# A change to a kernel

A Trainium2 kernel in raw Bass. Each change is traced through the code before it is run; then its result is given, and at the end why.

## The inputs

From the reference program:

~~~python
kernel_name = 'mk_xattn_seq_d1_seqx_r4_8f152c'
~~~

The reference program's inputs, by name, type and shape:

~~~text
x: float32 [8, 512, 256]
ctx_1024: float32 [8, 512, 256]
L0_xattn_scorer_logits: float32 [1, 512]
L0_xattn_ln1_g: float32 [256]
L0_xattn_ln1_b: float32 [256]
L0_xattn_c_attn_w: float32 [256, 768]
L0_xattn_c_attn_b: float32 [768]
L0_xattn_attn_proj_w: float32 [256, 256]
L0_xattn_attn_proj_b: float32 [256]
L0_xattn_lnx_g: float32 [256]
L0_xattn_lnx_b: float32 [256]
L0_xattn_q_attn_w: float32 [256, 256]
L0_xattn_q_attn_b: float32 [256]
L0_xattn_x_kv_w: float32 [256, 512]
L0_xattn_x_kv_b: float32 [512]
L0_xattn_x_proj_w: float32 [256, 256]
L0_xattn_x_proj_b: float32 [256]
L0_xattn_ln2_g: float32 [256]
L0_xattn_ln2_b: float32 [256]
L0_xattn_fc_w: float32 [256, 1024]
L0_xattn_fc_b: float32 [1024]
L0_xattn_mlp_proj_w: float32 [1024, 256]
L0_xattn_mlp_proj_b: float32 [256]
~~~

## The kernel

This version passes the check below. Parts that the changes do not touch are left out, as marked.

~~~python
from contextlib import ExitStack
import numpy as np
import concourse.bass as bass
from concourse import mybir
F32 = mybir.dt.float32
BF16 = mybir.dt.bfloat16
ACT = mybir.ActivationFunctionType
ALU = mybir.AluOpType
AX = mybir.AxisListType
P = 128
NB, T, H = 8, 512, 256
NH = 16
HD = H // NH
INNER = 4 * H
EPS = 1e-5
SCALE = HD ** -0.5
TB = T // P
HC = H // P
FC = INNER // P
GH = 4
NG = NH // GH
HP = NH // HC
VW = HD + 1
VROW = NH * VW + (32 - VW)
NEG = -3.0e38
STACK = 6 * HD
LAST = {"self": 0, "cross": 2}
KMAX = {"self": STACK, "cross": STACK + 3}
KALL = {kind: KMAX[kind] + 2 for kind in KMAX}
PARTS = {"q": (0, 1, 0, 1, 2, 0), "k": (0, 0, 1, 1, 0, 2)}
PAIRS = FC // 2
GELU_CUBIC = 0.044715
TP = 2
COLS = {}
# ... lines 35 to 37 left out
NCOL = sum(n for _, n in COLS.values())
ROWS = ("v1", "proj1", "v2", "proj2", "mlp")
TILES = 3
GT = GH * TILES
BEATS = NG * GT
LEAD = GT + 6
PV_AT, ON_AT, MT_AFTER = {4: (0, 1), 7: (2, 3)}, 10, 2
BEAT = ("M", "S", "PV", "MT", "ON", "plan")
MAX_BANKS, EXP_BANKS = 3, 2
PLAN = {
    "X": """0:dq2 9:dk2 1:L1 2:ma.3 4:m.3 8:v2.0 9:v2.1 11:t1.0 12:ta2.0 13:ta2.1 14:t1.1 15:p2.0
            17:p2.1 18:R2 19:q1.0 22:q1.1 24:k1.0 26:k1.1 26:t2.0 27:t2.1 31:f.0 33:u.0 33:f.1 35:u.1
            35:f.2 36:G.0 38:y.0 38:u.2 38:f.3 39:R3 41:u.3 41:f.4 42:G.1 43:u.4 43:f.5 44:y.1 46:u.5
            46:f.6 46:G.2""",
    "Y": """0:dq1 9:dk1 0:u.6 0:y.2 0:f.7 0:dR 2:u.7 3:G.3 5:y.3 4:R1 8:v1.0 8:v1.1 11:tc.0 12:ta1.0
            14:tc.1 14:ta1.1 16:p1.0 17:p1.1 20:k2.0 21:k2.1 22:ma.0 24:m.0 26:tx.0 27:tx.1 29:q2.0
            32:q2.1 35:ma.1 37:m.1 43:ma.2 45:m.2""",
}
UNUSUAL = {
    ("Y", 0): """0:dq1 0:dk1 0:dR 8:v1.0 9:v1.1""",
    ("X", 1): """0:tc.0< 0:tc.1< 0:R1< 0:ta1.0< 2:ta1.1< 4:p1.0< 5:p1.1< 7:k2.0< 9:k2.1< 12:v2.0 14:v2.1
            16:tx.0< 17:tx.1< 19:q2.0< 21:q2.1< 21:dq2 21:dk2 20:L1 22:R2 27:t1.0 28:t1.1 30:q1.0
            33:q1.1 36:k1.0 39:k1.1""",
    ("X", NB): """0:dq2 0:dk2 2:ma.3 4:m.3 8:v2.0 9:v2.1 12:ta2.0 13:ta2.1 15:p2.0 17:p2.1 18:R2 34:t2.0
            35:t2.1 37:f.0 39:u.0 39:f.1 42:u.1 42:f.2 42:G.0 45:y.0 45:u.2 45:f.3 46:R3""",
    ("Y", NB): """0:u.3 0:f.4 1:G.1 3:y.1 4:u.4 4:f.5 7:u.5 7:f.6 8:G.2 9:u.6 9:f.7 10:y.2 10:u.7 11:G.3
            11:y.3 13:ma.0 15:m.0 19:ma.1 21:m.1 25:ma.2 27:m.2 31:ma.3 33:m.3""",
    ("X", NB + 1): """12:ta2.0 12:ta2.1 12:p2.0 12:p2.1 12:t2.0 12:t2.1 12:f.0 12:f.1 12:u.0 12:u.1 12:f.2 12:G.0
            12:R3 12:u.2 12:f.3 12:y.0 12:u.3 12:G.1 12:f.4 12:u.4 12:y.1 12:f.5 12:u.5 12:G.2 12:f.6
            12:y.2 12:u.6 12:f.7 12:u.7""",
    ("Y", NB + 1): """0:G.3 0:y.3 0:ma.0 0:m.0 0:ma.1 0:m.1 0:ma.2 0:m.2 0:ma.3 2:m.3""",
}
OFFSET = {"L1": 1, "t1": 1, "q1": 1, "k1": 1, "v1": 1, "dq1": 1, "dk1": 1,
          "tc": 0, "k2": 0, "ta1": 0, "dR": 0, "R1": 0, "p1": 0, "tx": 0, "q2": 0,
          "v2": -1, "R2": -1, "R3": -2, "dq2": -1, "dk2": -1,
          "ta2": -2, "p2": -2, "t2": -2, "f": -2, "u": -2, "G": -2, "y": -2, "ma": -2, "m": -2}
FIRST, END = -1, NB + 2
def planned(slot, like, i):
    beats = [[] for _ in range(BEATS)]
    for word in UNUSUAL.get((slot, like), PLAN[slot]).split():
        beat, _, names = word.partition(":")
        for name in names.split(","):
            off = -1 if name.endswith("<") else 0
            name, _, part = name.rstrip("<").partition(".")
            off += OFFSET[name]
            if name in ("ma", "m") and part == "3" and slot == "X":
                off -= 1
            if 0 <= like + off < NB:
                beats[int(beat)].append((name, int(part or 0), like + off, i + off))
    return beats
def other(name):
    return name[0] + ("2" if name[1] == "1" else "1")
class Attn:
    def __init__(self, kind, like, i):
        off = 0 if kind == "self" else -1
        self.kind, self.like, self.b = kind, like + off, i + off
        if kind == "self":
            self.n = 0 if self.like == 0 else 2 * self.b - 1
        else:
            self.n = 2 * NB - 1 if self.like == NB - 1 else 2 * self.b + 2
def attention_of(slot, like, i):
    if slot == "X":
        return Attn("self", like, i) if 0 <= like < NB else None
    return Attn("cross", like, i) if 1 <= like <= NB else None
def items(like, i):
    slots = [("Y", like - 1, i - 1), ("X", like, i), ("Y", like, i), ("X", like + 1, i + 1)]
    around = [attention_of(*s) for s in slots]
    for s, slot in ((1, "X"), (2, "Y")):
        def fixed(name, position, part=None):
            at, tile = around[s + position // BEATS], position % BEATS
            if at is not None:
                yield name, tile if part is None else part, at.like, at.b, at, tile // GT
        plan = planned(slot, like, i)
        for beat in range(BEATS):
            for what in BEAT:
                if what in "MS":
                    yield from fixed(what, beat + (LEAD if what == "M" else 0))
                elif what == "PV" and beat % GT in PV_AT:
                    for kb in PV_AT[beat % GT]:
                        yield from fixed("PV", beat - beat % GT - GT, kb)
                elif what == "MT" and (beat + LEAD) % GT == MT_AFTER - 1:
                    yield from fixed("MT", beat + LEAD - GT)
                elif what == "ON" and beat % GT == ON_AT:
                    yield from fixed("ON", beat - GT)
                elif what == "plan":
                    for name, part, blike, b in plan[beat]:
                        yield name, part, blike, b, None, None
def is_dense(name):
    return name not in ("M", "S", "PV", "R1", "R2", "R3", "L1", "u", "G", "y", "ma", "dR", "dq1", "dk1", "dq2", "dk2")
# ... lines 127 to 134 left out
    def __init__(self, like):
        self.like, self.within = like, {}
    def after(self, name, part):
        for key in (name, f"{name}.{part}"):
            self.within[key] = self.within.get(key, 0) + 1
    def __call__(self, name):
        return STARTED[self.like].get(name, 0) + self.within.get(name, 0)
def ordered(like, i):
    seen = Seen(like)
    for item in items(like, i):
        yield item, seen
        seen.after(item[0], item[1])
MAX_TILES = ((3,), (2,), (1, 0))
EXP_TILES = ((0,), (1,), (2, 3))
def widths(kind):
    return [min(T, P * (q + 1) + LAST[kind]) for q in range(TB)]
def block_kernel(nc, x, ctx, logits, w_qkv, w_proj1, w_q2, w_kv2, w_proj2, w_fc, w_mlp, cols, rows, out):
    with ExitStack() as stack:
        def sb(name, shape, dt=F32):
            return stack.enter_context(nc.sbuf_tensor(name, shape, dt))
        def sem(name):
            return stack.enter_context(nc.semaphore(name))
        max_scores = stack.enter_context(nc.psum_tensor("max_scores", [P, MAX_BANKS, T], F32))
        scores = stack.enter_context(nc.psum_tensor("scores", [P, EXP_BANKS, T], F32))
        pv_out = stack.enter_context(nc.psum_tensor("pv_out", [P, T], F32))
        dense = stack.enter_context(nc.psum_tensor("dense", [P, 2, T], F32))
# ... lines 161 to 184 left out
        key_parts = inner[0:1, 3:5, :].bitcast(BF16).rearrange("p a (b t) -> p (a b) t", t=T)
        signs_both = inner[0:3, 5, :].bitcast(BF16)
        signs = {"minus": signs_both[:, 0:T], "plus": signs_both[:, T:2 * T]}
        parts = {s: sb(f"parts_{s}", [P, 3, HC, T], BF16) for s in "qk"}
        rest = {s: sb(f"rest_{s}", [P, HC, T]) for s in "qk"}
        gelu_temp = [normed[:].rearrange("p t h -> p (t h)").rearrange("p (c t) -> p c t", t=T), rest["q"][:], rest["k"][:]]
        gelu_temp.append(gelu_temp[0])
        q_stack = {k: sb(f"q_stack_{k}", [KALL[k], NH, T], BF16) for k in KALL}
        k_stack = {k: sb(f"k_stack_{k}", [KALL[k], NH, T], BF16) for k in KALL}
        v_ones = {k: sb(f"v_ones_{k}", [P, TB, VROW]) for k in KALL}
        row_max = sb("row_max", [P, 2, GH * TB])
        max_parts = sb("max_parts", [P, P], BF16)
        max_rows = sb("max_rows", [2 * GH * TB, P], BF16)
        WMAX = sum(widths("cross"))
# ... lines 199 to 210 left out
        consts_pool = sem("consts_pool")
        consts_dve = sem("consts_dve")
        const_rows_loaded = sem("const_rows_loaded")
        bias_rows_loaded = sem("bias_rows_loaded")
        x_loaded = sem("x_loaded")
        ctx_loaded = sem("ctx_loaded")
        resid_loaded = sem("resid_loaded")
        out_stored = sem("out_stored")
        stack_loaded = {n: sem(f"{n}_stacked") for n in ("q1", "k1", "q2", "k2")}
        max_loaded = sem("max_loaded")
        dense_made = sem("dense_made")
        max_scores_made = sem("max_scores_made")
        max_scores_read = sem("max_scores_read")
        scores_made = sem("scores_made")
# ... lines 225 to 233 left out
        turned = {n: sem(f"{n}_turned") for n in ("t1", "tc", "tx", "t2", "ta1", "ta2")}
# ... lines 235 to 238 left out
        v_ready = {n: sem(f"{n}_ready") for n in ("v1", "v2")}
        sum_ready = {n: sem(f"{n}_sum") for n in ("p1", "p2")}
# ... lines 241 to 246 left out
        resid_ready = {n: sem(f"{n}_added") for n in ("R1", "R2", "R3")}
        stats_ready = {n: sem(f"stats_{n}") for n in ("t1", "tx", "t2")}
        aggr_ready = {n: sem(f"aggr_{n}") for n in ("t1", "tx", "t2")}
        norm_step = {n: sem(f"norm_step_{n}") for n in ("t1", "tx", "t2")}
        norm_ready = {n: sem(f"norm_{n}") for n in ("t1", "tx", "t2")}
        gates_passed = sem("gates_passed")
        block = stack.enter_context(nc.Block())
        def wait(eng, sem_, value):
            if not (isinstance(value, int) and value <= 0):
                eng.wait_ge(sem_, value)
        def gate(eng, sem_, value):
            eng.wait_ge(sem_, value)
            eng.sem_inc(gates_passed, 1)
        def iterations(eng, body, after_first=None):
            for like in range(FIRST, END):
                body(like, like)
                if like == FIRST and after_first:
                    after_first()
# ... lines 265 to 281 left out
        def mask_of(kind, q):
            return mask[kind][:, 0:widths(kind)[q] - P * q]
        def prob_cols(kind):
            at, found = 0, []
            for k in range(TB):
                w = widths(kind)[TB - 1 - k]
                found.append((at, T - w, w))
                at += w
            return found
        @block.sync
        def _(sp):
            sp.dma_start(x_in[:], x[0].rearrange("(t p) h -> p t h", p=P)).then_inc(x_loaded, 16)
            sp.dma_start(col[:], cols).then_inc(params_loaded, 16)
            sp.dma_start(qkv_w[:], w_qkv.rearrange("(c p) n -> p c n", p=P)).then_inc(qkv_loaded, 16)
            sp.dma_start(row[:], rows.partition_broadcast(P)).then_inc(params_loaded, 16)
            sp.dma_start(key_bias[:], logits).then_inc(params_loaded, 16)
            for dst, src in ((proj1_w, w_proj1), (kv2_w, w_kv2), (q2_w, w_q2), (proj2_w, w_proj2),
                             (fc_w, w_fc), (mlp_w, w_mlp)):
                sp.dma_start(dst[:], src.rearrange("(c p) n -> p c n", p=P)).then_inc(weights_loaded, 16)
            sp.wait_ge(consts_pool, POOL_CONSTS)
            for dst, src in ((k_stack["self"][KMAX["self"]:KALL["self"], :, :], signs["minus"][0:2, :]),
                             (k_stack["cross"][KMAX["cross"]:KALL["cross"], :, :], signs["minus"][0:2, :]),
                             (q_stack["cross"][STACK:KMAX["cross"], :, :], signs["plus"][:])):
                sp.dma_start(dst, src.unsqueeze(1).to_broadcast([src.shape[0], NH, T])
                             ).then_inc(const_rows_loaded, 16)
            def key_bias_rows():
                sp.wait_ge(consts_dve, DVE_CONSTS)
                for r in range(3):
                    sp.dma_start(k_stack["cross"][STACK + r:STACK + r + 1, :, :],
                                 key_parts[0:1, r:r + 1, :].to_broadcast([1, NH, T])).then_inc(bias_rows_loaded, 16)
            def body(like, i):
                for (name, part, blike, b, at, g), seen in ordered(like, i):
                    if name == "dR":
                        wait(sp, resid_ready["R2"], seen("R2"))
                        sp.dma_start(hidden1[:], x[b].rearrange("(t p) h -> p t h", p=P)).then_inc(resid_loaded, 16)
                    if name == "tc" and part == HC - 1 and blike < NB - 1:
                        wait(sp, turned["tc"], (b + 1) * HC)
                        if blike + 2 < NB:
                            sp.dma_start(x_in[:], x[b + 2].rearrange("(t p) h -> p t h", p=P)).then_inc(x_loaded, 16)
                        else:
                            sp.dma_start(x_in[:], ctx[NB - 1].rearrange("(t p) h -> p t h", p=P)).then_inc(ctx_loaded, 16)
                    if name == "t1" and part == HC - 1:
                        wait(sp, turned["t1"], (b + 1) * HC)
                        if blike > 0:
                            sp.dma_start(x_in[:], ctx[b - 1].rearrange("(t p) h -> p t h", p=P)).then_inc(ctx_loaded, 16)
                        else:
                            sp.dma_start(x_in[:], x[1].rearrange("(t p) h -> p t h", p=P)).then_inc(x_loaded, 16)
                    if name in ("dq1", "dk1", "dq2", "dk2"):
                        name = name[1:]
                        kind = "self" if name[1] == "1" else "cross"
                        dst = (q_stack if name[0] == "q" else k_stack)[kind]
                        if kind == "cross":
                            sp.wait_ge(hi[name], (b + 1) * HC)
                        if blike > 0:
                            before = Attn(kind, blike - 1 + (kind == "cross"), b - 1 + (kind == "cross"))
                            wait(sp, scores_made, (before.n + 1) * BEATS)
                        src = parts[name[0]]
                        for p_, ready in ((0, hi), (1, mid), (2, lo)):
                            if ready is not hi or kind == "self":
                                sp.wait_ge(ready[name], (b + 1) * HC)
                            for r, which in enumerate(PARTS[name[0]]):
                                if which == p_:
                                    sp.dma_start(dst[r * HD:(r + 1) * HD, :, :],
                                                 src[:, p_].rearrange("p c t -> p (c t)")).then_inc(stack_loaded[name], 16)
                    if name == "MT":
                        sp.wait_ge(max_rows_ready, at.n * NG + g + 1)
                        sp.dma_start(q_stack[at.kind][KMAX[at.kind]:KALL[at.kind], g * GH:(g + 1) * GH, :],
                                     max_rows[:]).then_inc(max_loaded, 16)
                    if name == "m":
                        sp.wait_ge(out_ready, b * TB + part + 1)
                        sp.dma_start(out[b, part * P:(part + 1) * P, :], hidden2[:, part, :]).then_inc(out_stored, 16)
            iterations(sp, body, key_bias_rows)
            sp.wait_ge(out_stored, NB * TB * 16)
        @block.tensor
        def _(pe):
            pe.wait_ge(consts_pool, POOL_CONSTS)
            pe.wait_ge(qkv_loaded, 16)
            def turn(dst, src, part, ready=None, before=0):
                for t in range(TB):
                    if ready and part == 0:
                        pe.wait_ge(ready, before + t + 1)
                    last = pe.transpose(dst[:, t * P:(t + 1) * P], src[:, t, part * P:(part + 1) * P], ident[:])
                return last
            def by_feature(dst, w, at, src):
                for c in range(HC):
                    last = pe.matmul(dst, w[:, c, at:at + P], src[:, c, :], start=(c == 0), stop=(c == HC - 1))
                return last
            def by_token(dst, src, w, at, t, some=range(HC), chunks=HC):
                for c in some:
                    last = pe.matmul(dst, src[:, c, t * P:(t + 1) * P], w[:, c, at:at + H],
                                     start=(c == 0), stop=(c == chunks - 1))
                return last
            def body(like, i):
                k = 0
                recent = [x_ for x_ in items(like - 1, i - 1) if is_dense(x_[0])] if like > FIRST else []
                def claim():
                    if len(recent) >= 2:
                        wait(pe, *released(recent[-2]))
                    return (BEFORE[like] + k) % 2
                for item in items(like, i):
                    name, part, blike, b, at, g = item
                    if name == "M":
                        head, r = part // TILES, part % TILES
                        if part == 0:
                            n = "1" if at.kind == "self" else "2"
                            pe.wait_ge(stack_loaded["q" + n], (at.b + 1) * 6 * 16)
                            pe.wait_ge(stack_loaded["k" + n], (at.b + 1) * 6 * 16)
                            if at.kind == "self" and at.like == 0:
                                pe.wait_ge(const_rows_loaded, 3 * 16)
                                pe.wait_ge(consts_dve, 1)
                            if at.kind == "cross" and at.like == 0:
                                pe.wait_ge(bias_rows_loaded, 3 * 16)
                        rows_ = KMAX[at.kind]
                        W = widths(at.kind)
                        bank = part % MAX_BANKS
                        wait(pe, max_scores_read, at.n * BEATS + part + 1 - MAX_BANKS)
                        c0 = 0
                        for q in MAX_TILES[r]:
                            pe.matmul(max_scores[:, bank, c0:c0 + W[q]],
                                      q_stack[at.kind][0:rows_, head, q * P:(q + 1) * P],
                                      k_stack[at.kind][0:rows_, head, 0:W[q]], start=True, stop=False)
                            last = pe.matmul(max_scores[:, bank, c0 + q * P:c0 + W[q]], ident_b[:],
                                             mask_of(at.kind, q), start=False, stop=True)
                            c0 += W[q]
                        last.then_inc(max_scores_made, 1)
                    elif name == "S":
                        head, r = part // TILES, part % TILES
                        if part % GT == 0:
                            pe.wait_ge(max_loaded, (at.n * NG + g + 1) * 16)
                        rows_ = KALL[at.kind]
                        wait(pe, exp_done, at.n * BEATS + part + 1 - EXP_BANKS)
                        c0 = 0
                        for kb in EXP_TILES[r]:
                            _, q0, w = prob_cols(at.kind)[kb]
                            last = pe.matmul(scores[:, part % EXP_BANKS, c0:c0 + w],
                                             k_stack[at.kind][0:rows_, head, kb * P:(kb + 1) * P],
                                             q_stack[at.kind][0:rows_, head, q0:T], start=True, stop=True)
                            c0 += w
                        last.then_inc(scores_made, 1)
                    elif name == "PV":
                        pe.wait_ge(masked, at.n * NH * 2 + (g + 1) * GH * 2 - (TB - 1 - part))
                        if part == 0:
                            if g == 0:
                                pe.wait_ge(v_ready["v1" if at.kind == "self" else "v2"], (at.b + 1) * 2)
                        c0, q0, w = prob_cols(at.kind)[part]
                        for j in range(GH):
                            head = g * GH + j
                            last = pe.matmul(pv_out[32 * j:32 * j + 32, q0:T],
                                             v_ones[at.kind][:, part, head * VW:head * VW + 32],
                                             probs[:, head % (2 * GH), c0:c0 + w],
                                             start=(part == 0), stop=(part == TB - 1))
                        if part == TB - 1:
# ... lines 434 to 491 left out
        def _(act):
# ... lines 493 to 495 left out
            def column(name, part):
                at = COLS[name][0] + part
                return col[:, at:at + 1]
            def body(like, i):
                made = BEFORE[like]
                for (name, part, blike, b, at, g), seen in ordered(like, i):
                    if is_dense(name):
                        made = made + 1
                        d = dense[:, (BEFORE[like] + is_first[0]) % 2, :]
                        is_first[0] += 1
                    if name == "S":
                        head, r = part // TILES, part % TILES
                        if part % GT == 0:
                            wait(act, pv_done, at.n * NG + g - 1)
                        cols_ = prob_cols(at.kind)
                        c0, w = cols_[EXP_TILES[r][0]][0], sum(cols_[kb][2] for kb in EXP_TILES[r])
                        act.wait_ge(scores_made, at.n * BEATS + part + 1)
                        nc.scalar.activation(probs[:, head % (2 * GH), c0:c0 + w], scores[:, part % EXP_BANKS, 0:w],
                                             ACT.Exp, scale=SCALE).then_inc(exp_done, 1)
                    elif name == "PV" and part == TB - 1:
                        act.wait_ge(pv_done, at.n * NG + g + 1)
                        nc.scalar.copy(o_turn[:], pv_out[:]).then_inc(o_copied, 1)
                    elif name in ("t1", "tx", "t2"):
                        ln = {"t1": "ln1", "tx": "lnx", "t2": "ln2"}[name]
                        act.wait_ge(dense_made, made)
                        nc.scalar.activation((feat_a if name == "t1" else feat_b)[:, part, :], d, ACT.Identity,
                                             bias=column(ln + "_b", part), scale=column(ln + "_g", part)
                                             ).then_inc(turned[name], 1)
                    elif name in ("tc", "ta1", "ta2"):
                        act.wait_ge(dense_made, made)
                        nc.scalar.copy((feat_a if name == "tc" else feat_b)[:, part, :], d).then_inc(turned[name], 1)
                    elif name in hi:
                        if part == 0:
                            for n in "12":
                                wait(act, stack_loaded[name[0] + n], seen("d" + name[0] + n) * 96)
                        act.wait_ge(dense_made, made)
                        nc.scalar.activation(parts[name[0]][:, 0, part, :], d, ACT.Identity,
                                             bias=column(name, part)).then_inc(hi[name], 1)
                    elif name == "f":
                        act.wait_ge(dense_made, made)
                        nc.scalar.activation(inner[:, part, :], d, ACT.Identity,
                                             bias=column("fc_b", part)).then_inc(inner_ready, 1)
                        pair = part // 2
                        if part % 2 == 0:
                            wait(act, gelu_ready, b * PAIRS + (pair == 3))
                            if pair in (1, 2):
                                for n in "12":
                                    wait(act, lo["qk"[pair - 1] + n], seen("qk"[pair - 1] + n))
                        nc.scalar.activation(gelu_temp[pair][:, part % 2, :], d, ACT.Square,
                                             bias=column("fc_b", part)).then_inc(square_ready, 1)
                    elif name == "G":
                        act.wait_ge(cubic_ready, b * FC + 2 * part + 2)
                        nc.scalar.activation(gelu_temp[part], gelu_temp[part], ACT.Tanh,
                                             scale=GELU_CUBIC * (2 / np.pi) ** 0.5).then_inc(tanh_ready, 1)
            is_first = [0]
            def counted(like, i):
                is_first[0] = 0
                body(like, i)
            iterations(act, counted)
        @block.vector
        def _(dve):
            for kind in KALL:
                nc.vector.memset(v_ones[kind][:], 1.0)
            nc.vector.memset(max_parts[:], 0.0)
            dve.wait_ge(consts_pool, POOL_CONSTS)
            nc.vector.tensor_copy(ident_b[:], ident[:]).then_inc(consts_dve, 1)
            def split_key_bias():
                dve.wait_ge(params_loaded, 3 * 16)
# ... lines 564 to 575 left out
            def column(name, part):
                at = COLS[name][0] + part
                return col[:, at:at + 1]
            def bias_row(name):
                return row[:, ROWS.index(name), :]
            def statistics(name, src, b, seen):
                wait(dve, norm_step["t1"], seen("L1") * 4)
                wait(dve, norm_step["tx"], seen("p1.1") * 4)
                wait(dve, norm_step["t2"], seen("p2.1") * 4)
                for t in range(TB):
                    last = nc.vector.bn_stats(stats[:, t, :], src[:, t, :])
                last.then_inc(stats_ready[name], 1)
                gate(dve, stats_ready[name], b + 1)
                for t in range(TB):
                    last = nc.vector.bn_aggr(mean_var[:, t, :], stats[:, t, :])
                last.then_inc(aggr_ready[name], 1)
            def body(like, i):
                made, k = BEFORE[like], 0
                for (name, part, blike, b, at, g), seen in ordered(like, i):
# ... lines 595 to 601 left out
                    elif name == "M":
                        j, r = part // TILES % GH, part % TILES
                        W = widths(at.kind)
# ... lines 605 to 633 left out
                    elif name in hi:
# ... lines 635 to 641 left out
                        dve.wait_ge(remains[name], n)
                        nc.vector.tensor_copy(parts[name[0]][:, 1, part, :], rest[name[0]][:, part, :]).then_inc(mid[name], 1)
                    elif name in v_ready:
                        dve.wait_ge(dense_made, made)
                        kind = "self" if name == "v1" else "cross"
                        for t in range(2):
                            dst = v_ones[kind][:, 2 * part + t, 0:NH * VW].rearrange("p (h e) -> p h e", e=VW)[:, :, 0:HD]
                            last = nc.vector.tensor_tensor(
                                dst, d[:, t * H:(t + 1) * H].rearrange("p (h e) -> p h e", e=HD),
                                bias_row(name).rearrange("p (h e) -> p h e", e=HD), ALU.add)
# ... lines 652 to 700 left out
            def add_row(dst, src, name):
                return nc.gpsimd.tensor_tensor(dst, src, row[:, ROWS.index(name):ROWS.index(name) + 1, :]
                                               .to_broadcast([P, TB, H]), ALU.add)
# ... lines 704 to 716 left out
            def body(like, i):
                for (name, part, blike, b, at, g), seen in ordered(like, i):
                    if name == "R2":
                        pool.wait_ge(sum_ready["p1"], (b + 1) * TP)
                        wait(pool, sum_ready["p2"], seen("p2"))
                        add_row(hold[:], hidden1[:], "proj2").then_inc(resid_ready["R2"], 1)
                    elif name == "R1":
                        if blike == 0:
                            pool.wait_ge(params_loaded, 3 * 16)
                        pool.wait_ge(resid_loaded, (b + 1) * 16)
                        add_row(hidden1[:], hidden1[:], "proj1").then_inc(resid_ready["R1"], 1)
                    elif name == "L1":
                        normalise("t1", x_in, x_in, b)
                    elif name == "p1" and part == 1:
                        wait(pool, gelu_ready, seen("y"))
                        wait(pool, turned["t2"], seen("t2"))
                        normalise("tx", normed, hidden1, b)
                    elif name == "p2" and part == 1:
                        wait(pool, turned["tx"], seen("tx"))
                        normalise("t2", normed, hidden2, b)
                    elif name == "R3":
                        pool.wait_ge(norm_ready["t2"], (b + 1) * TB)
                        add_row(hidden2[:], hidden2[:], "mlp").then_inc(resid_ready["R3"], 1)
                    elif name in lo:
                        pool.wait_ge(mid[name], b * HC + part + 1)
                        nc.gpsimd.tensor_tensor(parts[name[0]][:, 2, part, :], rest[name[0]][:, part, :],
                                                parts[name[0]][:, 1, part, :], ALU.subtract).then_inc(lo[name], 1)
                    elif name == "S" and part % (2 * TILES) >= TILES:
                        gate(pool, exp_done, at.n * BEATS + part + 1)
                        s0 = (part // TILES - 1) % (2 * GH)
                        for kb in EXP_TILES[part % TILES]:
                            c0, q0, _ = prob_cols(at.kind)[kb]
                            v = probs[:, s0:s0 + 2, c0:c0 + P]
                            nc.gpsimd.affine_select(out=v, in_=v, compare_op=ALU.is_ge, fill=0.0,
                                                    base=q0 - kb * P + LAST[at.kind], pattern=[[0, 2], [1, P]],
                                                    channel_multiplier=-1).then_inc(masked, 1)
            iterations(pool, body)
DVE_CONSTS = 7
POOL_CONSTS = 9
def kernel(x, ctx_1024, L0_xattn_scorer_logits, L0_xattn_ln1_g, L0_xattn_ln1_b, L0_xattn_c_attn_w,
# ... lines 757 to 761 left out
    from concourse.bass_utils import run_bass_kernel_spmd
    def split_order(w):
        lead = w.shape[:-1]
        w = w.reshape(*lead, HP, HC, HD)
        return np.moveaxis(w, (-3, -2, -1), (-1, -3, -2)).reshape(*lead, H)
    def by_partition(v):
        return np.reshape(v, (-1, P)).T
    qkv, qkv_b = np.asarray(L0_xattn_c_attn_w), np.asarray(L0_xattn_c_attn_b)
    kv, kv_b = np.asarray(L0_xattn_x_kv_w), np.asarray(L0_xattn_x_kv_b)
    q2, q2_b = np.asarray(L0_xattn_q_attn_w), np.asarray(L0_xattn_q_attn_b)
# ... lines 772 to 788 left out
    args = [nc.dram_tensor(n, a.shape, mybir.dt.from_np(a.dtype), kind="ExternalInput").ap()
            for n, a in arrays.items()]
    args.append(nc.dram_tensor("out_y", (NB, T, H), F32, kind="ExternalOutput").ap())
# ... lines 792 to 794 left out
~~~

## The check

Each version is built for the chip and then run in the instruction-level simulator with its race detector on. The run must end, and the outputs must be finite and agree with the reference within bounds. A version can fail by a data race, a semaphore race, a deadlock, NaN or inf, wrong values, a read of memory that it has not written, or a refusal by the build. The simulator fills memory that was never written with NaN and refuses most reads of bytes that still belong to an earlier tile.

## Change 1, to the kernel above

~~~diff
--- before.py
+++ after.py
@@ -45,31 +45,40 @@
 BEAT = ("M", "S", "PV", "MT", "ON", "plan")
 MAX_BANKS, EXP_BANKS = 3, 2
 PLAN = {
-    "X": """0:dq2 9:dk2 1:L1 2:ma.3 4:m.3 8:v2.0 9:v2.1 11:t1.0 12:ta2.0 13:ta2.1 14:t1.1 15:p2.0
+    "X": """7:dq2.1< 7:dk2.1< 31:dq1.0 43:dk1.0 1:L1 2:ma.3 4:m.3 8:v2.0 9:v2.1 11:t1.0 12:ta2.0 13:ta2.1 14:t1.1 15:p2.0
             17:p2.1 18:R2 19:q1.0 22:q1.1 24:k1.0 26:k1.1 26:t2.0 27:t2.1 31:f.0 33:u.0 33:f.1 35:u.1
             35:f.2 36:G.0 38:y.0 38:u.2 38:f.3 39:R3 41:u.3 41:f.4 42:G.1 43:u.4 43:f.5 44:y.1 46:u.5
             46:f.6 46:G.2""",
-    "Y": """0:dq1 9:dk1 0:u.6 0:y.2 0:f.7 0:dR 2:u.7 3:G.3 5:y.3 4:R1 8:v1.0 8:v1.1 11:tc.0 12:ta1.0
+    "Y": """7:dq1.1 7:dk1.1 31:dk2.0 43:dq2.0 0:u.6 0:y.2 0:f.7 0:dR 2:u.7 3:G.3 5:y.3 4:R1 8:v1.0 8:v1.1 11:tc.0 12:ta1.0
             14:tc.1 14:ta1.1 16:p1.0 17:p1.1 20:k2.0 21:k2.1 22:ma.0 24:m.0 26:tx.0 27:tx.1 29:q2.0
             32:q2.1 35:ma.1 37:m.1 43:ma.2 45:m.2""",
 }
 UNUSUAL = {
-    ("Y", 0): """0:dq1 0:dk1 0:dR 8:v1.0 9:v1.1""",
-    ("X", 1): """0:tc.0< 0:tc.1< 0:R1< 0:ta1.0< 2:ta1.1< 4:p1.0< 5:p1.1< 7:k2.0< 9:k2.1< 12:v2.0 14:v2.1
-            16:tx.0< 17:tx.1< 19:q2.0< 21:q2.1< 21:dq2 21:dk2 20:L1 22:R2 27:t1.0 28:t1.1 30:q1.0
-            33:q1.1 36:k1.0 39:k1.1""",
-    ("X", NB): """0:dq2 0:dk2 2:ma.3 4:m.3 8:v2.0 9:v2.1 12:ta2.0 13:ta2.1 15:p2.0 17:p2.1 18:R2 34:t2.0
-            35:t2.1 37:f.0 39:u.0 39:f.1 42:u.1 42:f.2 42:G.0 45:y.0 45:u.2 45:f.3 46:R3""",
-    ("Y", NB): """0:u.3 0:f.4 1:G.1 3:y.1 4:u.4 4:f.5 7:u.5 7:f.6 8:G.2 9:u.6 9:f.7 10:y.2 10:u.7 11:G.3
-            11:y.3 13:ma.0 15:m.0 19:ma.1 21:m.1 25:ma.2 27:m.2 31:ma.3 33:m.3""",
-    ("X", NB + 1): """12:ta2.0 12:ta2.1 12:p2.0 12:p2.1 12:t2.0 12:t2.1 12:f.0 12:f.1 12:u.0 12:u.1 12:f.2 12:G.0
+    ("Y", -1): """0:dq1.0 0:dk1.0 0:dq1.1 0:dk1.1 8:v1.0 8:v1.1 9:L1> 10:t1.0> 11:t1.1> 13:q1.0> 14:q1.1> 33:k1.0> 35:k1.1> 36:dq1.0>
+            38:dk1.0> 38:dq1.1> 38:dk1.1>""",
+    ("X", 0): """0:dR 2:v1.0 3:v1.1 5:tc.0 6:tc.1 10:k2.0 12:k2.1 16:v2.0> 18:v2.1> 20:R1 31:dk2.0""",
+    ("Y", 0): "",
+    ("X", 1): """0:dk2.1< 1:L1 5:t1.0 7:t1.1 12:ta1.0< 13:ta1.1< 14:p1.0< 15:p1.1< 18:tx.0< 19:tx.1< 20:R2 21:q2.0<
+            22:q2.1< 23:dq2.0< 23:dq2.1< 25:k1.0 27:k1.1 31:dk1.0 34:q1.0 36:q1.1 43:dq1.0""",
+    ("X", NB - 1): """7:dq2.1< 7:dk2.1< 31:dk2.0 2:ma.3 4:m.3 8:v2.0 9:v2.1 12:ta2.0 13:ta2.1 15:p2.0 17:p2.1 18:R2 20:tc.0 21:tc.1
+            23:k2.0 25:k2.1 26:t2.0 27:t2.1 31:f.0 33:u.0 33:f.1 35:u.1 35:f.2 36:G.0 38:y.0 38:u.2 38:f.3 39:R3
+            41:u.3 41:f.4 42:G.1 43:u.4 43:f.5 44:y.1 46:u.5 46:f.6 46:G.2""",
+    ("Y", NB - 1): """0:dk2.1 0:u.6 0:y.2 0:f.7 0:dR 2:u.7 3:G.3 5:y.3 4:R1 12:ta1.0 13:ta1.1 14:p1.0 15:p1.1 18:tx.0
+            19:tx.1 21:q2.0 22:q2.1 23:dq2.0 23:dq2.1 26:ma.0 28:m.0 35:ma.1 37:m.1 38:ma.2 40:m.2""",
+    ("X", NB): "0:ma.3 0:m.3",
+    ("Y", NB): """8:v2.0 9:v2.1 12:ta2.0 13:ta2.1 15:p2.0 17:p2.1 18:R2 24:t2.0 25:t2.1 28:f.0 30:u.0 30:f.1 32:u.1
+            32:f.2 33:G.0 35:y.0 35:u.2 35:f.3 36:R3 38:u.3 38:f.4 39:G.1 40:u.4 40:f.5 41:y.1 43:u.5 43:f.6 43:G.2
+            45:u.6 45:y.2 45:f.7""",
+    ("X", NB + 1): """0:u.7< 0:G.3< 1:y.3< 3:ma.0< 3:m.0< 5:ma.1< 5:m.1< 8:ma.2< 8:m.2< 9:ma.3 9:m.3 12:ta2.0 12:ta2.1
+            12:p2.0 12:p2.1 12:t2.0 12:t2.1 12:f.0 12:f.1 12:u.0 12:u.1 12:f.2 12:G.0
             12:R3 12:u.2 12:f.3 12:y.0 12:u.3 12:G.1 12:f.4 12:u.4 12:y.1 12:f.5 12:u.5 12:G.2 12:f.6
             12:y.2 12:u.6 12:f.7 12:u.7""",
     ("Y", NB + 1): """0:G.3 0:y.3 0:ma.0 0:m.0 0:ma.1 0:m.1 0:ma.2 0:m.2 0:ma.3 2:m.3""",
 }
+EMPTY = (("Y", 0), ("X", NB))
 OFFSET = {"L1": 1, "t1": 1, "q1": 1, "k1": 1, "v1": 1, "dq1": 1, "dk1": 1,
           "tc": 0, "k2": 0, "ta1": 0, "dR": 0, "R1": 0, "p1": 0, "tx": 0, "q2": 0,
-          "v2": -1, "R2": -1, "R3": -2, "dq2": -1, "dk2": -1,
+          "v2": -1, "R2": -1, "R3": -2, "dq2": 0, "dk2": 0,
           "ta2": -2, "p2": -2, "t2": -2, "f": -2, "u": -2, "G": -2, "y": -2, "ma": -2, "m": -2}
 FIRST, END = -1, NB + 2
 def planned(slot, like, i):
@@ -77,8 +86,8 @@
     for word in UNUSUAL.get((slot, like), PLAN[slot]).split():
         beat, _, names = word.partition(":")
         for name in names.split(","):
-            off = -1 if name.endswith("<") else 0
-            name, _, part = name.rstrip("<").partition(".")
+            off = {"<": -1, ">": 1}.get(name[-1], 0)
+            name, _, part = name.rstrip("<>").partition(".")
             off += OFFSET[name]
             if name in ("ma", "m") and part == "3" and slot == "X":
                 off -= 1
@@ -99,17 +108,20 @@
     if slot == "X":
         return Attn("self", like, i) if 0 <= like < NB else None
     return Attn("cross", like, i) if 1 <= like <= NB else None
+def beside(slot, like, i, way):
+    step = way if slot == ("X" if way < 0 else "Y") else 0
+    there = ("Y" if slot == "X" else "X", like + step, i + step)
+    return beside(*there, way) if there[:2] in EMPTY else there
 def items(like, i):
-    slots = [("Y", like - 1, i - 1), ("X", like, i), ("Y", like, i), ("X", like + 1, i + 1)]
-    around = [attention_of(*s) for s in slots]
-    for s, slot in ((1, "X"), (2, "Y")):
+    for slot in "XY":
+        around = [attention_of(*at) for at in (beside(slot, like, i, -1), (slot, like, i), beside(slot, like, i, 1))]
         def fixed(name, position, part=None):
-            at, tile = around[s + position // BEATS], position % BEATS
+            at, tile = around[1 + position // BEATS], position % BEATS
             if at is not None:
                 yield name, tile if part is None else part, at.like, at.b, at, tile // GT
         plan = planned(slot, like, i)
         for beat in range(BEATS):
-            for what in BEAT:
+            for what in BEAT if (slot, like) not in EMPTY else ("plan",):
                 if what in "MS":
                     yield from fixed(what, beat + (LEAD if what == "M" else 0))
                 elif what == "PV" and beat % GT in PV_AT:
@@ -189,8 +201,8 @@
         rest = {s: sb(f"rest_{s}", [P, HC, T]) for s in "qk"}
         gelu_temp = [normed[:].rearrange("p t h -> p (t h)").rearrange("p (c t) -> p c t", t=T), rest["q"][:], rest["k"][:]]
         gelu_temp.append(gelu_temp[0])
-        q_stack = {k: sb(f"q_stack_{k}", [KALL[k], NH, T], BF16) for k in KALL}
-        k_stack = {k: sb(f"k_stack_{k}", [KALL[k], NH, T], BF16) for k in KALL}
+        q_stack = [[sb(f"q_stack_{k}{h}", [KALL["cross"], NH // 2, T], BF16) for h in range(2)] for k in range(2)]
+        k_stack = [[sb(f"k_stack_{k}{h}", [KALL["cross"], NH // 2, T], BF16) for h in range(2)] for k in range(2)]
         v_ones = {k: sb(f"v_ones_{k}", [P, TB, VROW]) for k in KALL}
         row_max = sb("row_max", [P, 2, GH * TB])
         max_parts = sb("max_parts", [P, P], BF16)
@@ -211,7 +223,7 @@
         consts_pool = sem("consts_pool")
         consts_dve = sem("consts_dve")
         const_rows_loaded = sem("const_rows_loaded")
-        bias_rows_loaded = sem("bias_rows_loaded")
+        cross_rows_loaded = sem("cross_rows_loaded")
         x_loaded = sem("x_loaded")
         ctx_loaded = sem("ctx_loaded")
         resid_loaded = sem("resid_loaded")
@@ -299,16 +311,29 @@
                              (fc_w, w_fc), (mlp_w, w_mlp)):
                 sp.dma_start(dst[:], src.rearrange("(c p) n -> p c n", p=P)).then_inc(weights_loaded, 16)
             sp.wait_ge(consts_pool, POOL_CONSTS)
-            for dst, src in ((k_stack["self"][KMAX["self"]:KALL["self"], :, :], signs["minus"][0:2, :]),
-                             (k_stack["cross"][KMAX["cross"]:KALL["cross"], :, :], signs["minus"][0:2, :]),
-                             (q_stack["cross"][STACK:KMAX["cross"], :, :], signs["plus"][:])):
-                sp.dma_start(dst, src.unsqueeze(1).to_broadcast([src.shape[0], NH, T])
-                             ).then_inc(const_rows_loaded, 16)
-            def key_bias_rows():
-                sp.wait_ge(consts_dve, DVE_CONSTS)
-                for r in range(3):
-                    sp.dma_start(k_stack["cross"][STACK + r:STACK + r + 1, :, :],
-                                 key_parts[0:1, r:r + 1, :].to_broadcast([1, NH, T])).then_inc(bias_rows_loaded, 16)
+            for turn_ in range(2):
+                for half in range(2):
+                    sp.dma_start(k_stack[turn_][half][KMAX["self"]:KALL["self"], :, :],
+                                 signs["minus"][0:2, :].unsqueeze(1).to_broadcast([2, NH // 2, T])
+                                 ).then_inc(const_rows_loaded, 16)
+            def rows_for_cross(n):
+                if n == 2:
+                    sp.wait_ge(consts_dve, DVE_CONSTS)
+                for half in range(2):
+                    queries, keys = q_stack[n % 2][half], k_stack[n % 2][half]
+                    if n == 2:
+                        for dst, src in ((keys[KMAX["cross"]:KALL["cross"], :, :], signs["minus"][0:2, :]),
+                                         (queries[STACK:KMAX["cross"], :, :], signs["plus"][:])):
+                            sp.dma_start(dst, src.unsqueeze(1).to_broadcast([src.shape[0], NH // 2, T])
+                                         ).then_inc(cross_rows_loaded, 16)
+                        for r in range(3):
+                            sp.dma_start(keys[STACK + r:STACK + r + 1, :, :],
+                                         key_parts[0:1, r:r + 1, :].to_broadcast([1, NH // 2, T])).then_inc(cross_rows_loaded, 16)
+                    elif n == 2 * NB - 1:
+                        sp.dma_start(keys[STACK:KALL["cross"], :, :], k_stack[0][half][STACK:KALL["cross"], :, :]
+                                     ).then_inc(cross_rows_loaded, 16)
+                        sp.dma_start(queries[STACK:KMAX["cross"], :, :], q_stack[0][half][STACK:KMAX["cross"], :, :]
+                                     ).then_inc(cross_rows_loaded, 16)
             def body(like, i):
                 for (name, part, blike, b, at, g), seen in ordered(like, i):
                     if name == "dR":
@@ -329,12 +354,13 @@
                     if name in ("dq1", "dk1", "dq2", "dk2"):
                         name = name[1:]
                         kind = "self" if name[1] == "1" else "cross"
-                        dst = (q_stack if name[0] == "q" else k_stack)[kind]
+                        n = Attn(kind, blike + (kind == "cross"), b + (kind == "cross")).n
+                        dst = (q_stack if name[0] == "q" else k_stack)[n % 2][part]
                         if kind == "cross":
                             sp.wait_ge(hi[name], (b + 1) * HC)
-                        if blike > 0:
-                            before = Attn(kind, blike - 1 + (kind == "cross"), b - 1 + (kind == "cross"))
-                            wait(sp, scores_made, (before.n + 1) * BEATS)
+                        wait(sp, scores_made, (n - 1) * BEATS - (BEATS // 2 if part == 0 else 0))
+                        if name == "k2" and part == 1:
+                            rows_for_cross(n)
                         src = parts[name[0]]
                         for p_, ready in ((0, hi), (1, mid), (2, lo)):
                             if ready is not hi or kind == "self":
@@ -342,15 +368,15 @@
                             for r, which in enumerate(PARTS[name[0]]):
                                 if which == p_:
                                     sp.dma_start(dst[r * HD:(r + 1) * HD, :, :],
-                                                 src[:, p_].rearrange("p c t -> p (c t)")).then_inc(stack_loaded[name], 16)
+                                                 src[part * P // 2:(part + 1) * P // 2, p_].rearrange("p c t -> p (c t)")).then_inc(stack_loaded[name], 16)
                     if name == "MT":
                         sp.wait_ge(max_rows_ready, at.n * NG + g + 1)
-                        sp.dma_start(q_stack[at.kind][KMAX[at.kind]:KALL[at.kind], g * GH:(g + 1) * GH, :],
+                        sp.dma_start(q_stack[at.n % 2][g // 2][KMAX[at.kind]:KALL[at.kind], g % 2 * GH:(g % 2 + 1) * GH, :],
                                      max_rows[:]).then_inc(max_loaded, 16)
                     if name == "m":
                         sp.wait_ge(out_ready, b * TB + part + 1)
                         sp.dma_start(out[b, part * P:(part + 1) * P, :], hidden2[:, part, :]).then_inc(out_stored, 16)
-            iterations(sp, body, key_bias_rows)
+            iterations(sp, body)
             sp.wait_ge(out_stored, NB * TB * 16)
         @block.tensor
         def _(pe):
@@ -382,15 +408,19 @@
                     name, part, blike, b, at, g = item
                     if name == "M":
                         head, r = part // TILES, part % TILES
+                        if part in (0, BEATS // 2):
+                            n = "1" if at.kind == "self" else "2"
+                            halves = 2 * at.b + (1 if part == 0 else 2)
+                            pe.wait_ge(stack_loaded["q" + n], halves * 6 * 16)
+                            pe.wait_ge(stack_loaded["k" + n], halves * 6 * 16)
                         if part == 0:
-                            n = "1" if at.kind == "self" else "2"
-                            pe.wait_ge(stack_loaded["q" + n], (at.b + 1) * 6 * 16)
-                            pe.wait_ge(stack_loaded["k" + n], (at.b + 1) * 6 * 16)
                             if at.kind == "self" and at.like == 0:
-                                pe.wait_ge(const_rows_loaded, 3 * 16)
+                                pe.wait_ge(const_rows_loaded, 4 * 16)
                                 pe.wait_ge(consts_dve, 1)
-                            if at.kind == "cross" and at.like == 0:
-                                pe.wait_ge(bias_rows_loaded, 3 * 16)
+                            if at.n in (2, 2 * NB - 1):
+                                pe.wait_ge(cross_rows_loaded, (10 if at.n == 2 else 14) * 16)
+                        half, head = head // (NH // 2), head % (NH // 2)
+                        queries, keys = q_stack[at.n % 2][half], k_stack[at.n % 2][half]
                         rows_ = KMAX[at.kind]
                         W = widths(at.kind)
                         bank = part % MAX_BANKS
@@ -398,8 +428,8 @@
                         c0 = 0
                         for q in MAX_TILES[r]:
                             pe.matmul(max_scores[:, bank, c0:c0 + W[q]],
-                                      q_stack[at.kind][0:rows_, head, q * P:(q + 1) * P],
-                                      k_stack[at.kind][0:rows_, head, 0:W[q]], start=True, stop=False)
+                                      queries[0:rows_, head, q * P:(q + 1) * P],
+                                      keys[0:rows_, head, 0:W[q]], start=True, stop=False)
                             last = pe.matmul(max_scores[:, bank, c0 + q * P:c0 + W[q]], ident_b[:],
                                              mask_of(at.kind, q), start=False, stop=True)
                             c0 += W[q]
@@ -409,13 +439,15 @@
                         if part % GT == 0:
                             pe.wait_ge(max_loaded, (at.n * NG + g + 1) * 16)
                         rows_ = KALL[at.kind]
+                        half, head = head // (NH // 2), head % (NH // 2)
+                        queries, keys = q_stack[at.n % 2][half], k_stack[at.n % 2][half]
                         wait(pe, exp_done, at.n * BEATS + part + 1 - EXP_BANKS)
                         c0 = 0
                         for kb in EXP_TILES[r]:
                             _, q0, w = prob_cols(at.kind)[kb]
                             last = pe.matmul(scores[:, part % EXP_BANKS, c0:c0 + w],
-                                             k_stack[at.kind][0:rows_, head, kb * P:(kb + 1) * P],
-                                             q_stack[at.kind][0:rows_, head, q0:T], start=True, stop=True)
+                                             keys[0:rows_, head, kb * P:(kb + 1) * P],
+                                             queries[0:rows_, head, q0:T], start=True, stop=True)
                             c0 += w
                         last.then_inc(scores_made, 1)
                     elif name == "PV":
@@ -762,8 +794,8 @@
     from concourse.bass_utils import run_bass_kernel_spmd
     def split_order(w):
         lead = w.shape[:-1]
-        w = w.reshape(*lead, HP, HC, HD)
-        return np.moveaxis(w, (-3, -2, -1), (-1, -3, -2)).reshape(*lead, H)
+        w = w.reshape(*lead, 2, HP // 2, HC, HD)
+        return np.moveaxis(w, (-4, -3, -2, -1), (-3, -1, -4, -2)).reshape(*lead, H)
     def by_partition(v):
         return np.reshape(v, (-1, P)).T
     qkv, qkv_b = np.asarray(L0_xattn_c_attn_w), np.asarray(L0_xattn_c_attn_b)
~~~

### Trace

1. The hunks in order.
- PLAN, UNUSUAL, EMPTY, OFFSET: `dq*`/`dk*` split into parts .0/.1; warm-up and tail re-planned; ("Y",0) and ("X",NB) become plan-only slots.
- `planned`: a ">" suffix adds +1.
- `beside`/`items`: neighbours skip empty slots.
- Stacks: `q_stack[n % 2][half]`, `k_stack[n % 2][half]`, shape [101, 8, 512] BF16.
- `cross_rows_loaded` replaces `bias_rows_loaded`; `const_rows_loaded` gets 4 DMAs.
- SP: `rows_for_cross`, half-stack DMAs, new `scores_made` thresholds; MT goes to the half-stack.
- PE: `halves` waits on `stack_loaded`; M and S read half-stacks.
- Host: `split_order` permutes weights as (c, half, d, hp).

2. Space. Before: four stacks of 16·512·2 = 16 KiB per partition. After: eight of 8 KiB. Both total 64 KiB.

3. Sequence numbers. Self b=0..7 gives n = 0,1,3,5,...,13. Cross b=0..6 gives 2,4,...,14, and b=7 gives 15. Stack 0 serves n=0 and cross 2..14; stack 1 serves self 1..13 and cross 15. The previous user of a stack is n-2.

4. Is a half-stack overwritten before its reader ends? SP waits `(n - 1) * BEATS - (BEATS // 2 if part == 0 else 0)`. For n=4, part 0 needs 144-24=120 = 2·48+24: n=2's heads 0..7 have finished S. Part 1 needs 144: all of n=2. M of a tile precedes its S on PE, and the Trainium skill on TensorE says matmuls complete in program order. Closed.

5. Are the constant rows right? At n=2, SP has waited for 48 (n=0 done), then writes key rows 99:101, query rows 96:99 and key rows 96..98 for both halves: 5 DMAs each, 10 in all, matching PE's 10·16. At n=15 four copies bring the total to 14, matching PE. Their sources in stack 0 were waited for by PE before n=2's M, and SP's `scores_made` wait of 14·48 carries that order. MT writes rows 99:101 for cross and 96:98 for self, so a cross MT does not touch the copied query rows. Closed.

6. Does the permutation fit the DMA? The source covers 64 partitions × 1024 elements, the destination 16 × 4096; both are 65536. Source partition half·64 + d·4 + hp lands on row d, head hp·2+c. `split_order` places (2, 4, HC, HD) as (c, half, d, hp), the same index. Closed.

7. Do the increments serve PE's half waits? At part 0, PE waits `halves = 2 * at.b + 1`, so `stack_loaded["q1"]` ≥ 96 for b=0 and likewise on k1. Each part issues 6 DMAs of 16 on that one semaphore. ("Y",-1) has `0:dq1.0 0:dk1.0 0:dq1.1 0:dk1.1`.
 For n=0 the `scores_made` threshold is negative, so it is skipped. The hi/mid/lo waits of `dq1.1` were already met by `dq1.0`. SP therefore issues `dq1.1`'s six DMAs without any wait for `dq1.0`'s completion, so twelve can be in flight on `q1_stacked`.

8. Could queue order make 96 mean "part 0 has landed"? The Trainium skill on DMA says HWDGE completion is not FIFO per issuing engine, and that with two DMAs sharing one semaphore a wait can be filled by the later one's early engine increments. Here 96 can be reached with increments of part 1 while a part 0 DMA is outstanding. PE then reads `queries[0:96, 0, ...]` of half 0 behind a wait that does not identify its writers. The question stays open in the bad sense.

9. Is the steady state different? `dq2.0` is at Y beat 43 and `dq2.1<` at the next X beat 7. For b=1 (n=4), part 1 waits for `scores_made` 144, met before M part 0 of n=4 at X beat 30. SP has no wait on `stack_loaded`; ACT waits on it, but later, at q1. PE's wait for 3·96 could thus also count part 1, unless PE has learned of ACT's wait by then. At ("Y",NB-1), `23:dq2.0 23:dq2.1` are adjacent again. In the old code one wait covered all six DMAs of a batch, and the next batch was issued only after `scores_made`, so no intermediate count was ever used.

10. Do ACT's waits still count correctly? `seen("dq1") * 96` counts each part once and each part gives 96. q1.0 at X beat 19 follows `dq2.1<` at 7; q2.0 at Y beat 29 follows `dq1.1` at 7. These are full totals. Closed.

11. Is `v_ones["self"]` overwritten early? ("Y",-1) `8:v1.0 8:v1.1` gives b=0. ("X",0) `2:v1.0 3:v1.1`, with OFFSET 1 and no suffix, gives b=1. n=0 runs in ("X",0), and its first PV (g=0) comes at beat 16 (beat 4 of the second group, position 0).
 DVE's v1 branch shows only `dve.wait_ge(dense_made, made)` before writing `v_ones[kind]`. Formerly, PE's order placed v1 at Y beat 8, after the last PV at Y beat 7. Now batch 1's values replace batch 0's before PV, and the PV wait `(at.b + 1) * 2 = 2` still passes.

12. Is that overwrite a race or an ordered one? PE's M at beat 16 waits for `max_scores_read` 32 (part 34), which DVE's program puts after its beat-3 writes. The overwrite looks ordered, so batch 0's self attention would use batch 1's values: finite but wrong. Part of the DVE body is left out, but an added wait for n=0's PV there would block those M reads.

13. Does the empty-slot logic hold? `beside("Y", -1, i, 1)` is ("X",0); from ("X",0) forward, ("Y",0) is skipped to ("X",1). From ("Y",7) forward, ("X",8) is skipped to ("Y",8). M of n=15 starts at Y7 beat 30, after `dq2` at 23. No cycle appears.

14. Weighing. Two faults stand. The half-stack waits can be met by increments of the other half, beginning with the first M of the kernel; the wrong V for batch 0 would appear only when outputs are compared. The semaphore fault is reached first, provided the detector treats same-queue DMAs as unordered, as the Trainium skill does; otherwise the wrong values decide. The forecast is a semaphore race on `q1_stacked`/`k1_stacked`.

Verdict before the run: it fails with a semaphore race (chance of passing: 6 in 100).

### Result

The version failed with a data race.

~~~text
RaceCondition: Single-core race (core 0)
WRITE(q_stack_00) without proper synchronization with prior op WRITE(q_stack_00) that updates q1_stacked to 16, but this WRITE only waited on q1_stacked >= 0. Both are SDMA packets (numbered per (queue, engine) ring, over the whole run, in the order their producers registered them): prior is packets on HWDGE queue of SP (qSPDynamicHW) engines 0,1,2,3,4,5,6,7,8,9,10,11,12,13,14,15 (#16 on engine 0); current is packets on HWDGE queue of SP (qSPDynamicHW) engines 0,1,2,3,4,5,6,7,8,9,10,11,12,13,14,15 (#28 on engine 0): same ring (engine 0), but no packet from #16 up to (not including) #28 carries [cut]
Prior Instruction I-71 :  SP DMACopy wait:S[q1_hi]>=2 out=[dt.bfloat16@q_stack_00_set:[[4096, 16], [1024, 4], [1, 1024]]] in=[dt.bfloat16@parts_q_set:[[3072, 64], [1, 1], [1, 1024]]] queue=qSPDynamicHW mode=Copy oob_is_err=True cce_op=AluOpType.bypass single_packet=False ant_dge_precooked=False  update:S[q1_stacked]+=16
Current Instruction I-89 :  SP DMACopy wait:S[q1_hi]>=2 out=[dt.bfloat16@q_stack_00_set:[[4096, 16], [1024, 4], [1, 1024]]] in=[dt.bfloat16@parts_q_set:[[3072, 64], [1, 1], [1, 1024]]] queue=qSPDynamicHW mode=Copy oob_is_err=True cce_op=AluOpType.bypass single_packet=False ant_dge_precooked=False  update:S[q1_stacked]+=16
~~~

## Trying a fix

The message, cut near its end, pairs two SP writes of `q_stack_00`, I-71 and I-89, packets #16 and #28. Slot ("X", -1) has no `UNUSUAL` entry, so the new `PLAN["X"]` words `31:dq1.0 43:dk1.0`, offset 1, issue batch 0: twelve DMAs. Then ("Y", -1) issues `0:dq1.0 0:dk1.0` for batch 0 again, with no wait on the first six. The duplicate words must go; the default slot already loads those halves.

Two further faults need mending. Part 1 increments are unordered against PE's half waits (steps 7 and 8), so SP must first wait for the earlier part. Batch 1's V overwrites batch 0's (step 11), and `tc.0` prevents delaying it. Batch 0 can borrow `v_ones["cross"]` if `v2` moves past n=0's last PV, and `t1` after it.

~~~diff
--- before.py
+++ after.py
@@ -55,9 +55,9 @@
 }
 UNUSUAL = {
-    ("Y", -1): """0:dq1.0 0:dk1.0 0:dq1.1 0:dk1.1 8:v1.0 8:v1.1 9:L1> 10:t1.0> 11:t1.1> 13:q1.0> 14:q1.1> 33:k1.0> 35:k1.1> 36:dq1.0>
+    ("Y", -1): """0:dq1.1 0:dk1.1 8:v1.0 8:v1.1 9:L1> 10:t1.0> 11:t1.1> 13:q1.0> 14:q1.1> 33:k1.0> 35:k1.1> 36:dq1.0>
             38:dk1.0> 38:dq1.1> 38:dk1.1>""",
-    ("X", 0): """0:dR 2:v1.0 3:v1.1 5:tc.0 6:tc.1 10:k2.0 12:k2.1 16:v2.0> 18:v2.1> 20:R1 31:dk2.0""",
+    ("X", 0): """0:dR 2:v1.0 3:v1.1 5:tc.0 6:tc.1 10:k2.0 12:k2.1 20:R1 31:dk2.0""",
     ("Y", 0): "",
-    ("X", 1): """0:dk2.1< 1:L1 5:t1.0 7:t1.1 12:ta1.0< 13:ta1.1< 14:p1.0< 15:p1.1< 18:tx.0< 19:tx.1< 20:R2 21:q2.0<
+    ("X", 1): """0:dk2.1< 1:L1 8:v2.0 9:v2.1 10:t1.0 11:t1.1 12:ta1.0< 13:ta1.1< 14:p1.0< 15:p1.1< 18:tx.0< 19:tx.1< 20:R2 21:q2.0<
             22:q2.1< 23:dq2.0< 23:dq2.1< 25:k1.0 27:k1.1 31:dk1.0 34:q1.0 36:q1.1 43:dq1.0""",
     ("X", NB - 1): """7:dq2.1< 7:dk2.1< 31:dk2.0 2:ma.3 4:m.3 8:v2.0 9:v2.1 12:ta2.0 13:ta2.1 15:p2.0 17:p2.1 18:R2 20:tc.0 21:tc.1
@@ -362,4 +362,5 @@
                         if name == "k2" and part == 1:
                             rows_for_cross(n)
+                        wait(sp, stack_loaded[name], (2 * b + part) * 6 * 16)
                         src = parts[name[0]]
                         for p_, ready in ((0, hi), (1, mid), (2, lo)):
@@ -460,5 +461,5 @@
                             head = g * GH + j
                             last = pe.matmul(pv_out[32 * j:32 * j + 32, q0:T],
-                                             v_ones[at.kind][:, part, head * VW:head * VW + 32],
+                                             v_ones[at.kind if at.n else "cross"][:, part, head * VW:head * VW + 32],
                                              probs[:, head % (2 * GH), c0:c0 + w],
                                              start=(part == 0), stop=(part == TB - 1))
@@ -676,5 +677,5 @@
                     elif name in v_ready:
                         dve.wait_ge(dense_made, made)
-                        kind = "self" if name == "v1" else "cross"
+                        kind = "self" if name == "v1" and b else "cross"
                         for t in range(2):
                             dst = v_ones[kind][:, 2 * part + t, 0:NH * VW].rearrange("p (h e) -> p h e", e=VW)[:, :, 0:HD]
~~~

Each half-stack is now loaded once per batch, and every batch of six increments follows those counted before it. Batch 0's V stays in `v_ones["cross"]` through the PV at ("X", 1) beat 7; `v2` at beat 8 follows it on PE, and DVE waits for that matmul. No tile is added. The remaining risk is a left-out wait that assumes the old order of slots, in the warm-up or the tail, which none of the printed lines can exclude. Chance of passing: 66 in 100.

The patched version passed the check.

The run confirms that the patched version passes, though it was not run on a chip. Dropping the duplicate words cures the reported fault; the added SP wait is skipped for `b` = 0, part 0, so it could not have ordered that pair. The SP wait and the move of V were tested only together with it, so neither is proven alone. The SP wait gives up the overlap of a name's two halves, and `v2` of batch 0 and `t1` of batch 2 lose their earlier beats. That `v1` and `v2` read `feat_a`, which `tc` and `t1` rewrite, is inferred, since PE's lines for them are left out. "Once per batch" above is too broad: a half-stack is loaded once for each n that uses it, so batch 0 loads stack 0 for n=0 and n=2, and batch 7 loads stack 1 for n=13 and n=15.

## Why change 1 failed

The rule stands in the message: a place on the same ring does not by itself order a later write after an earlier one. Before the change, `0:dq1 9:dk1` in `PLAN["Y"]` named each load of batch 0 once.

Equal source values do not excuse the repeat. Three batch-0 parts make 288, exactly PE's wait for batch 1's first half, so that wait can pass on batch 0's increments alone (not run).

The trace in hindsight. Step 7 went wrong in taking the words of `("Y", -1)` as batch 0's whole load; no step expanded slot `("X", -1)`, where `FIRST = -1` and the fallback to `PLAN[slot]` show the first copy. Step 4's "Closed" does not cover the second copy either: nothing orders it against n=0's first M reads, which the first copy's 96 can let through.

Step 10's "`seen("dq1") * 96` counts each part once" misses the same repeat: batch 0's part 0 is counted twice. Its conclusion still holds, since every copy is counted and every copy adds 96. Step 14's forecast of a semaphore race is wrong too: the repeated write precedes the first M.

The ambiguity of steps 7 to 9 is a separate fault, which the run did not reach. Between DMA increments of equal size, as here, one that a wait did not count races when it is ordered neither after that wait nor after the increments it counted, and part 1's were neither. In the patched version SP's wait on `stack_loaded[name]` puts them after the counted ones.

The V overwrite of step 11 stands in the printed lines of the failing version (not run alone). In the patched version batch 0's V lies in `v_ones["cross"]` while batch 1's goes to `v_ones["self"]`.

To carry over. When a schedule table with default rows is re-planned, expand the first iterations of every slot, including those that fall back to the default, and check that each (name, part, batch) occurs exactly once. A repeat that is meant to stay must wait for the first load, and the counts must include it.
